# A change to a kernel

A Trainium2 kernel in raw Bass. Each change is traced through the code before it is run; then its result is given, and at the end why.

## The kernel

This version passes the check below. Parts that the changes do not touch are left out, as marked.

~~~python
from contextlib import ExitStack
import concourse.bass as bass
import numpy as np
from concourse import mybir
P = 128
B, S, E = 16, 64, 512
T = B * S
NT = T // P
KC = E // P
H, G, D = 32, 8, 128
J = H // G
GB = 4
NB = G // GB
BW = GB * D
HALF = T // 2
PAIRS = NT // 2
JS = J * S
SC = PAIRS * JS
QB = 32
NQ = SC // QB
# ... lines 21 to 30 left out
Q_SCALE = float(1.0 / np.sqrt(D))
# ... lines 32 to 35 left out
FR = mybir.dt.float32r
# ... lines 37 to 40 left out
def rope_constants():
    inv = np.float32(1.0) / np.float32(THETA) ** (np.arange(0, D, 2, dtype=np.float32) / np.float32(D))
# ... lines 43 to 45 left out
def build(nc, x, ctx_t, pos, mask0, mask1, gate_in, wq0, wq1, wk0, wk1, wv0, wv1, wo0, wo1, router_t, up_t, glu_t, down_t,
# ... lines 47 to 58 left out
    def alloc(where, *buffers):
        return [where.enter_context(nc.sbuf_tensor(n, shape, dt)) for n, shape, dt in buffers]
    with stack:
        ps_q = [stack.enter_context(nc.psum_tensor(f"ps_q{i}", [P, 512], F32)) for i in range(2)]
        ps_s = stack.enter_context(nc.psum_tensor("ps_s", [P, SC], F32))
        ps_b = [stack.enter_context(nc.psum_tensor(f"ps_b{i}", [P, 512], F32)) for i in range(4)]
        ps_h = [ps_s[:, 0:512], ps_s[:, 512:1024]]
        (x_sb, hT_hi, hT_lo, cos_q, sin_q, ident, ones, gates_in, gates, eps_ln, eps_rms, zero_b, ln_buf, ln_stats_sb, ln_mv,
         ln_sd_sb, ln_rs_sb) = alloc(
            stack, ("x_sb", [P, NT, E], F32), ("hT_hi", [P, KC, T], FR), ("hT_lo", [P, KC, T], FR),
            ("cos_q", [P, T], F32), ("sin_q", [P, T], F32), ("ident", [P, P], F32), ("ones", [P, S], F32),
            ("gates_in", [P, 4], F32), ("gates", [P, 4], F32), ("eps_ln", [P, 1], F32), ("eps_rms", [P, 1], F32),
            ("zero_b", [P, 1], F32), ("ln_buf", [P, 2, E], F32), ("ln_stats", [P, NT, 6], F32), ("ln_mv", [P, NT, 2], F32),
            ("ln_sd", [P, NT], F32), ("ln_rs", [P, NT], F32))
        mask_i, = alloc(stack, ("mask_i", [P, 2, PAIRS, 2, QB], I32))
        alloc(stack, ("pad_small", [P, 200], F32))
# ... lines 75 to 78 left out
        with ExitStack() as a:
            kw_first = alloc(a, ("kw_raw0", [P, KC, BW], F32), ("kw_hi0", [P, KC, BW], FR), ("kw_lo0", [P, KC, BW], FR))
        with ExitStack() as a:
            wq_raw, wq_hi, wq_lo = alloc(a, ("wq_raw", [P, KC, J * D], F32), ("wq_hi", [P, KC, J * D], FR), ("wq_lo", [P, KC, J * D], FR))
        with ExitStack() as a:
            u_raw, r_raw, rT_hi, rT_lo, gu1 = alloc(a, ("u_raw", [P, KC, FI], F32), ("r_raw", [P, KC, P], F32), ("rT_hi", [P, KC, P], FR),
                                                    ("rT_lo", [P, KC, P], FR), ("gu1", [P, 2, FH], F32))
        with ExitStack() as a:
            d_raw, = alloc(a, ("d_raw", [P, FT, E], F32))
        with ExitStack() as a:
            l_lg, l_top, l_rep, l_mx, l_ex, l_sum, l_rec, m_T, l_m, mT_hi, mT_lo = alloc(
# ... lines 90 to 92 left out
        alloc(stack, ("region_first", [P, 3 * KC * BW], F32))
        with ExitStack() as here:
            pos_i, pos_f, pos_t, pos_ix = alloc(
                here, ("pos_i", [P, NT], I32), ("pos_f", [P, NT], F32), ("pos_t", [P, NT], F32), ("pos_ix", [P, NT], I32))
            alloc(here, ("pad_pos", [P, 224], F32))
            cT_hi, cT_lo, vs_hi, vs_lo, kw_hi1, kw_lo1, kw_raw1 = alloc(
                here, ("cT_hi", [P, KC, T], FR), ("cT_lo", [P, KC, T], FR), ("vs_hi", [P, NT, BW], FR), ("vs_lo", [P, NT, BW], FR),
                ("kw_hi1", [P, KC, BW], FR), ("kw_lo1", [P, KC, BW], FR), ("kw_raw1", [P, KC, BW], F32))
            kw_raw, kw_hi, kw_lo = pair(kw_first, (kw_raw1, kw_hi1, kw_lo1))
            with ExitStack() as a:
                c_raw, = alloc(a, ("c_raw", [P, KC, T], F32))
            kT_st, = alloc(here, ("kT_st", [P, GB, T], F32))
            with ExitStack() as a:
                rope_rows, = alloc(a, ("rope_rows", [P, NT, 2 * D], F32))
            k_t1, k_t2, k_sq, k_ss = alloc(here, ("k_t1", [P, 2, BW], F32), ("k_t2", [P, 2, BW], F32), ("k_sq", [P, BW], F32),
                                           ("k_ss", [P, 3, GB], F32))
        with ExitStack() as a:
            g_raw, = alloc(a, ("g_raw", [P, KC, FI], F32))
        with ExitStack() as a:
            f_hi, f_lo, sg, gu, hid = alloc(
                a, ("f_hi", [P, 2, KC, P], FR), ("f_lo", [P, 2, KC, P], FR), ("sg", [P, 2, FH], F32), ("gu", [P, 2, FH], F32),
                ("hid", [P, FI], F32))
        with ExitStack() as a:
            a_raw, b_raw, aT_hi, aT_lo, bT_hi, bT_lo = alloc(
                a, ("a_raw", [P, KC, P], F32), ("b_raw", [LM, LO], F32), ("aT_hi", [P, KC, P], FR),
                ("aT_lo", [P, KC, P], FR), ("bT_hi", [LM, LO], FR), ("bT_lo", [LM, LO], FR))
        alloc(stack, ("region_second", [P, 4 * KC * P + 4 * FH + FI], F32))
        with ExitStack() as here:
# ... lines 121 to 133 stand in the diff
                ("qk_in", [P, 2], F32), ("qk_w", [P, 1], F32))
        with ExitStack() as here:
            dT_hi, dT_lo, x_lgT, uT_hi, uT_lo, hdT_hi, hdT_lo = alloc(
                here, ("dT_hi", [P, FT, E], FR), ("dT_lo", [P, FT, E], FR), ("x_lgT", [NX, T], F32), ("uT_hi", [P, KC, FI], FR),
                ("uT_lo", [P, KC, FI], FR), ("hdT_hi", [P, FT, P], FR), ("hdT_lo", [P, FT, P], FR))
            (x_lg, x_ex, x_p, x_top, x_rep, x_w) = alloc(
                here, ("x_lg", [P, NT, NX], F32), ("x_ex", [P, NT, NX], F32), ("x_p", [P, NT, NX], F32), ("x_top", [P, NT, 8], F32),
                ("x_rep", [P, NT, NX], F32), ("x_w", [P, NT, NX], F32))
            alloc(here, ("pad_moe", [P, 576], F32))
            (gT_hi, gT_lo, x_mx, x_sum, x_rec, x_two) = alloc(
                here, ("gT_hi", [P, KC, FI], FR), ("gT_lo", [P, KC, FI], FR), ("x_mx", [P, NT], F32),
# ... lines 145 to 148 left out
        att_signals = {"wq_in": 16 * G, "wo_in": 16 * G, "k_in0": 16 * G, "k_in1": 16 * G, "v_in": 32 * G, "mask_in": 16,
                       "wq_hi": J * G, "wq_lo": J * G, "wo_hi": J * G, "wo_lo": J * G}
        for per_unit, names in ((1, "scored s_turned s_masked mx_part mx_other s_max s_shifted p_exp sm_part sm_other sm_all p_rec "
                                    "p_normed p_turned p_hi p_lo"),
                                (J, "q_done q_rot o_done o_hi o_lo y_done y_added")):
            for name in names.split():
                att_signals[name] = per_unit * units
        ln_signals = {"sd": 2, "rs": 2} | dict.fromkeys(("stats", "moments", "normed", "transposed", "hi", "lo"), NT)
        att = [Stage("att")]
        att.append(Stage("att", att[0], att_signals))
        lns = [Stage("ln")]
# ... lines 160 to 166 left out
        def wide(t, inner):
            return t.unsqueeze(2).to_broadcast([t.shape[0], t.shape[1], inner])
        def three(dst, l_hi, l_lo, r_hi, r_lo, first, last):
            nc.tensor.matmul(dst, l_hi, r_hi, start=first, stop=False)
            nc.tensor.matmul(dst, l_hi, r_lo, start=False, stop=False)
            return nc.tensor.matmul(dst, l_lo, r_hi, start=False, stop=last)
# ... lines 173 to 182 left out
        def ln_sd(act, c, h, parts=HALVES):
            act.wait_ge(*c("moments", parts[h][1]))
            own = slice(*parts[h])
            nc.scalar.activation(ln_sd_sb[:, own], ln_mv[:, own, 1], ACT.Sqrt, bias=eps_ln[:, 0:1]).then_inc(c["sd"], 1)
# ... lines 187 to 190 left out
        def ln_norm(dve, c, i):
# ... lines 192 to 195 left out
            nc.vector.tensor_scalar(ln_buf[:, i % 2, :], x_sb[:, i, :], ln_mv[:, i, 0:1], ln_rs_sb[:, i:i + 1],
                                    ALU.subtract, ALU.mult).then_inc(c["normed"], 1)
        def ln_turn(pe, c, i):
            pe.wait_ge(*c("normed", i + 1))
            if i >= 2:
                pe.wait_ge(*c("lo", i - 1))
# ... lines 202 to 204 left out
        def ln_high(act, c, i):
            act.wait_ge(*c("transposed", i + 1))
            nc.scalar.activation(hT_hi[:, :, i * P:(i + 1) * P], ps_h[i % 2].rearrange("p (k t) -> p k t", k=KC),
                                 ACT.Copy).then_inc(c["hi"], 1)
        def ln_low(dve, c, i):
            dve.wait_ge(*c("hi", i + 1))
            nc.vector.tensor_tensor(hT_lo[:, :, i * P:(i + 1) * P], ps_h[i % 2].rearrange("p (k t) -> p k t", k=KC),
                                    hT_hi[:, :, i * P:(i + 1) * P].bitcast(F32), ALU.subtract).then_inc(c["lo"], 1)
# ... lines 213 to 224 left out
        kv_banks = [ps_q[0], ps_q[1], ps_b[0], ps_b[1]]
# ... lines 226 to 237 left out
        def prep_pool(pool):
# ... lines 239 to 241 left out
            nc.gpsimd.memset(ones[:, :], 1.0).then_inc(c["consts"], 1)
            nc.gpsimd.memset(eps_ln[:, :], EPS).then_inc(c["consts"], 1)
            nc.gpsimd.memset(eps_rms[:, :], D * EPS).then_inc(c["consts"], 1)
# ... lines 245 to 251 left out
        def prep_dve(dve):
# ... lines 253 to 256 left out
            nc.vector.tensor_scalar(pos_t[:, :], pos_f[:, :], 0.0, float(MAX_POS), ALU.is_lt, ALU.mult).then_inc(c["pos_ok"], 1)
# ... lines 258 to 272 left out
        def prep_act(act):
# ... lines 274 to 276 left out
            nc.scalar.activation(ln_sd_sb[:, 0:1], zero_b[:, 0:1], ACT.Sqrt, bias=eps_ln[:, 0:1]).then_inc(c["table"], 1)
            for m in range(2 * KC):
                k, half = m % KC, m // KC
                if half == 0:
                    act.wait_ge(kv[f"first{k}"], 16)
                    nc.scalar.activation(kw_hi[0][:, k, :], kw_raw[0][:, k, :], ACT.Copy).then_inc(kv["w_hi"], 1)
                act.wait_ge(c[f"ctx{m}"], 16)
                own = slice(half * HALF, (half + 1) * HALF)
                nc.scalar.activation(cT_hi[:, k, own], c_raw[:, k, own], ACT.Copy).then_inc(c["ctx_hi"], 1)
        def tables_pe(pe, h):
# ... lines 287 to 291 left out
            for kind in range(2):
                for t in range(PAIRS):
                    last = nc.tensor.transpose(ps_b[2 + kind][:, t * P:(t + 1) * P], rope_rows[:, h * PAIRS + t, kind * D:(kind + 1) * D], ident[:, :])
                last.then_inc(c["tables_t"], 1)
        def tables_act(act, h):
            for kind in range(2):
                act.wait_ge(prep["tables_t"], 2 * h + kind + 1)
                nc.scalar.activation((cos_q, sin_q)[kind][:, h * HALF:(h + 1) * HALF], ps_b[2 + kind][:, :], ACT.Copy).then_inc(prep["tables"], 1)
# ... lines 300 to 302 left out
        def kv_split_wait(eng, n):
            eng.wait_ge(kv["w_hi"], 4 * (n + 1))
            if n:
                eng.wait_ge(kv["w_lo"], 4 * n)
            else:
                eng.wait_ge(kv["w0_lo"], 4)
        def kv_sync_spill(sp, n):
# ... lines 310 to 321 left out
            else:
                v = VALUE_BLOCKS.index(n)
                sp.wait_ge(c["v_hi"], NT * (v + 1))
                sp.wait_ge(c["v_lo"], NT * (v + 1))
                for st, dr in ((vs_hi, v_hi_dram), (vs_lo, v_lo_dram)):
                    for g in range(GB):
                        sp.dma_start(dr[lay, cb * GB + g, :, :].rearrange("p (i d) -> p i d", d=D), st[:, :, g * D:(g + 1) * D].bitcast(F32)).then_inc(c["v_spilled"], 16)
# ... lines 329 to 351 left out
        def kv_consumed(pe, n, i):
            kind, lay, cb = BLOCKS[n]
            if kind == "v":
                pe.wait_ge(kv["v_lo"], NT * VALUE_BLOCKS.index(n) + i + 1)
# ... lines 356 to 375 left out
        def kv_pe(pe):
# ... lines 377 to 386 left out
            for n in range(LATE):
# ... lines 388 to 390 left out
                for i in range(NT) if n else range(4, NT):
# ... lines 392 to 395 left out
                    bank = kv_banks[i % 4]
# ... lines 397 to 414 left out
        def kv_stage_keys(act, cb, i):
# ... lines 416 to 419 left out
            nc.scalar.activation(kT_st[:, :, i * P:(i + 1) * P], ps_b[2 + i % 2].rearrange("p (g t) -> p g t", g=GB),
                                 ACT.Copy).then_inc(c["k_staged1"], 1)
        def kv_values_hi(act, n, i):
# ... lines 423 to 427 left out
            nc.scalar.activation(vs_hi[:, i, :], kv_bank(n, i)[:, :], ACT.Copy).then_inc(c["v_hi"], 1)
        def kv_values_lo(dve, n, i):
            c = kv
            v = VALUE_BLOCKS.index(n)
            dve.wait_ge(c["v_hi"], NT * v + i + 1)
            nc.vector.tensor_tensor(vs_lo[:, i, :], kv_bank(n, i)[:, :], vs_hi[:, i, :].bitcast(F32),
                                    ALU.subtract).then_inc(c["v_lo"], 1)
        def kv_act(act):
            c = kv
            def weights_hi(n):
# ... lines 438 to 441 left out
                for k in range(KC):
                    nc.scalar.activation(kw_hi[w][:, k, :], kw_raw[w][:, k, :], ACT.Copy).then_inc(c["w_hi"], 1)
            def key_norm(cb, n, i):
# ... lines 445 to 447 left out
                nc.scalar.activation(k_sq[:, :], kv_banks[i % 4][:, :], ACT.Square).then_inc(c["k_sq"], 1)
                act.wait_ge(c["k_ssq"], NT * cb + i + 1)
                nc.scalar.activation(k_ss[:, 1, :], k_ss[:, 0, :], ACT.Sqrt, bias=eps_ln[:, 0:1], scale=1.0 / D).then_inc(c["k_rms"], 1)
# ... lines 451 to 501 left out
        def kv_dve(dve):
            c = kv
            half_d = D // 2
            def rotate_key(cb, n, i):
                half = i % 2
                tok = slice(half * HALF, (half + 1) * HALF)
                bank = kv_banks[i % 4]
# ... lines 509 to 513 left out
                nc.vector.tensor_tensor(k_t1[:, i % 2, :], bank[:, :], cos_q[:, tok], ALU.mult).then_inc(c["k_cos"], 1)
                nc.vector.tensor_tensor(k_t2[0:half_d, i % 2, :], bank[half_d:D, :], sin_q[half_d:D, tok], ALU.mult).then_inc(c["k_cos"], 1)
                nc.vector.tensor_tensor(k_t2[half_d:D, i % 2, :], bank[0:half_d, :], sin_q[0:half_d, tok], ALU.mult).then_inc(c["k_read0"], 1)
            def normed_key(cb, n, i):
# ... lines 518 to 526 left out
                nc.vector.tensor_tensor(k_t1[:, i % 2, :].rearrange("p (g d) -> p g d", g=GB), kv_banks[i % 4].rearrange("p (g d) -> p g d", g=GB),
                                        wide(k_ss[:, 2, :], D), ALU.mult).then_inc(c["k_done1"], 1)
            for n in range(LATE):
# ... lines 530 to 532 left out
                for i in range(NT):
                    if kind == "v":
                        kv_values_lo(dve, n, i)
                    elif lay == 0:
# ... lines 537 to 541 left out
                    if n == 2 and i == NT - 1:
                        dve.wait_ge(att[0]["mask_in"], 16)
                        nc.vector.tensor_scalar(offset0[:, :, :, :, :], mask_i[:, :, :, :, :], 0.0, MASKED, ALU.is_equal, ALU.mult).then_inc(att[0]["masks"], 1)
# ... lines 545 to 557 left out
        def att_wq_high(act, lay, g, j):
            c = att[lay]
            act.wait_ge(*c("wq_in", 16 * (g + 1)))
            if not (isinstance(g, int) and g == 0):
                act.wait_ge(*c("q_done", 8 * g - J + j + 1))
            nc.scalar.activation(wq_hi[:, :, j * D:(j + 1) * D], wq_raw[:, :, j * D:(j + 1) * D], ACT.Copy).then_inc(c["wq_hi"], 1)
        def att_wq_low(pool, lay, g, j):
            c = att[lay]
            pool.wait_ge(*c("wq_hi", 4 * g + j + 1))
            nc.gpsimd.tensor_tensor(wq_lo[:, :, j * D:(j + 1) * D], wq_raw[:, :, j * D:(j + 1) * D],
                                    wq_hi[:, :, j * D:(j + 1) * D].bitcast(F32), ALU.subtract).then_inc(c["wq_lo"], 1)
        def att_wq_split(sp, lay, n):
            sp.wait_ge(*att[lay]("wq_hi", 4 * n))
            sp.wait_ge(*att[lay]("wq_lo", 4 * n))
        def first_scores(lay, g, h):
            return lay == 0 and isinstance(g, int) and (g, h) == (0, 1)
        def second_first_scores(lay, g, h):
            return lay == 1 and isinstance(g, int) and (g, h) == (0, 1)
        def last_step(lay, g, h):
            return lay == 1 and isinstance(g, int) and (g, h) == (G - 1, 1)
        def att_mask(eng, lay, u, h):
            c = att[lay]
            if lay == 0:
                if isinstance(u, int) and u == 0:
                    eng.wait_ge(*c("masks", 1))
                eng.wait_ge(*c("s_turned", u + 1))
# ... lines 584 to 590 stand in the diff
        def att_shift(eng, lay, u):
            c = att[lay]
            eng.wait_ge(*c("s_max", u + 1))
            sc = s_sb.rearrange("p (n k) -> p n k", k=QB)
            eng.tensor_tensor(sc, sc, wide(mx_c[:, :], QB), ALU.subtract).then_inc(c["s_shifted"], 1)
        def att_normalise(eng, lay, u):
            c = att[lay]
            eng.wait_ge(*c("p_rec", u + 1))
            pr = p_sb.rearrange("p (n k) -> p n k", k=QB)
            eng.tensor_tensor(pr, pr, wide(p_rec[:, :], QB), ALU.mult).then_inc(c["p_normed"], 1)
        def att_probs_low(eng, lay, u):
            c = att[lay]
            eng.wait_ge(*c("p_hi", u + 1))
            eng.tensor_tensor(p_lo[:, :], pT[:, :], p_hi[:, :].bitcast(F32), ALU.subtract).then_inc(c["p_lo"], 1)
        def att_sync(sp, lay):
# ... lines 606 to 610 left out
            def load_v(g):
                sp.dma_start(v_hi[:, :, :].bitcast(F32), v_hi_dram[lay, g].rearrange("p (i d) -> p i d", d=D)).then_inc(c["v_in"], 16)
                sp.dma_start(v_lo[:, :, :].bitcast(F32), v_lo_dram[lay, g].rearrange("p (i d) -> p i d", d=D)).then_inc(c["v_in"], 16)
# ... lines 614 to 638 left out
            sp.wait_ge(*c("scored", 1))
# ... lines 640 to 642 left out
            def steady(g, wq, k):
                wo_split(g)
                load_wo(g)
                sp.wait_ge(*c("scored", 2 * g))
                load_k(g, 1)
                if k:
                    sp.wait_ge(*c("scored", 2 * g + 1))
# ... lines 650 to 659 left out
        LN_BESIDE = {0: (0, 1), 1: (2, 3), 2: (), 3: ()}
        def att_steps(eng, step):
            step(0, 0, True, False, False, False)
            step(0, 1, True, True, False, True)
            step(1, 0, True, True, True, False)
            step(1, 1, True, True, True, True)
            with eng.Fori(2, G - 1) as g:
                step(g, 0, True, True, True, False)
# ... lines 668 to 705 stand in the diff
                        last = nc.tensor.matmul(ps_s[par * S:(par + 1) * S, t * JS:(t + 1) * JS], kT[:, h, b:b + S], qT[:, h, :, b:b + S],
                                                start=True, stop=True)
                last.then_inc(c["scored"], 1)
            def values(u, h, g):
                pe.wait_ge(*c("p_hi", u + 1))
                pe.wait_ge(*c("p_lo", u + 1))
                pe.wait_ge(*c("v_in", 32 * (g + 1)))
                if not (isinstance(u, int) and u == 0):
                    pe.wait_ge(*c("y_added", 4 * u))
                elif lay == 0:
                    pe.wait_ge(kv["v_lo"], 2 * NT * NB)
                for half in range(2):
                    for tt in range(2):
                        t = 2 * half + tt
                        cols = slice(t * JS, (t + 1) * JS)
                        for n, (v_part, p_part) in enumerate(((v_hi, p_hi), (v_hi, p_lo), (v_lo, p_hi))):
                            for par in range(2):
                                rows = slice(par * S, (par + 1) * S)
                                last = nc.tensor.matmul(ps_b[2 * half + par][:, tt * JS:(tt + 1) * JS], v_part[rows, h * PAIRS + t, :],
# ... lines 725 to 727 left out
            def project_out(u, h, g, t):
# ... lines 729 to 734 left out
                for j in range(J):
                    last = three(ps_b[t][:, :], o_hi[:, t, j, :], o_lo[:, t, j, :], wo_hi[:, j, :], wo_lo[:, j, :], j == 0, j == J - 1)
                last.then_inc(c["y_done"], 1)
            def step(g, h, do_project, do_score, do_finish, next_wq):
                us, up = 2 * g + h - 1, 2 * g + h - 2
                if lay == 0 and isinstance(g, int) and (g, h) == (0, 0):
                    for i in range(3):
                        kv_late_tile(pe, i)
                    for j in range(J):
# ... lines 744 to 757 stand in the diff
                if do_project:
                    if not first_scores(lay, g, h):
                        project(g, h, 1)
                    if at_first:
                        ln_turn(pe, lns[2], PAIRS)
                        ln_turn(pe, lns[2], PAIRS + 1)
                    project(g, h, 2)
                    if at_first:
# ... lines 766 to 771 left out
                for t in range(PAIRS):
                    if second_first_scores(lay, g, h) and t == 1:
                        square_sums(us + 1, 1)
                    if do_finish:
                        project_out(up, h, g - 1, t)
                    if last_step(lay, g, h) and t == 0:
                        square_sums(us + 1, 1)
            if lay == 0:
                pe.wait_ge(*lns[0]("lo", NT))
                pe.wait_ge(kv["k_done1"], NT * NB)
            else:
                pe.wait_ge(*lns[2]("lo", PAIRS))
            att_steps(pe, step)
            last = 2 * G - 1
            score(last, 1, G - 1)
# ... lines 787 to 794 left out
        def att_act(act, lay, beside):
            c = att[lay]
            def wo_high(g, j):
                act.wait_ge(*c("wo_in", 16 * (g + 1)))
                if not (isinstance(g, int) and g == 0):
                    act.wait_ge(*c("y_done", 8 * g))
                nc.scalar.activation(wo_hi[:, j, :], wo_raw[:, j, :], ACT.Copy).then_inc(c["wo_hi"], 1)
            def queries(u, h, j):
# ... lines 803 to 815 stand in the diff
                act.wait_ge(*c("s_shifted", u + 1))
                nc.scalar.activation(p_sb[:, :], s_sb[:, :], ACT.Exp, bias=zero_b[:, 0:1],
                                     scale=1.0 if lay else Q_SCALE).then_inc(c["p_exp"], 1)
            def probs_high(u):
                act.wait_ge(*c("p_turned", u + 1))
                if not (isinstance(u, int) and u == 0):
                    act.wait_ge(*c("o_done", 4 * u))
                nc.scalar.activation(p_hi[:, :], pT[:, :], ACT.Copy).then_inc(c["p_hi"], 1)
            def out_high(u, n):
                half, par = divmod(n, 2)
                act.wait_ge(*c("o_done", 4 * u + n + 1))
                nc.scalar.activation(o_hi[:, 2 * half:2 * half + 2, :, par * S:(par + 1) * S],
                                     ps_b[n].rearrange("p (t j q) -> p t j q", t=2, j=J), ACT.Copy).then_inc(c["o_hi"], 1)
            def step(g, h, do_project, do_score, do_finish, next_wq):
                uq, us, up = 2 * g + h, 2 * g + h - 1, 2 * g + h - 2
                if lay == 0 and isinstance(g, int) and (g, h) == (0, 0):
# ... lines 832 to 837 left out
                if do_score and lay:
                    norms(us)
                if do_finish and h == 0 and not (isinstance(g, int) and g == 1):
                    for j in range(J):
                        wo_high(g - 1, j)
                for j in range(J):
# ... lines 844 to 848 left out
                    if second_first_scores(lay, g, h) and j == 3:
                        exponentials(us)
                    if do_project and lay:
                        queries(uq, h, j)
                        if isinstance(g, int) and (g, h) == (0, 0) and j in (1, 2):
# ... lines 854 to 857 left out
                if do_score and not second_first_scores(lay, g, h):
                    exponentials(us)
                if last_step(lay, g, h):
                    norms(us + 1)
                if next_wq:
                    att_wq_high(act, lay, g + 1, 3)
                if do_score:
                    probs_high(us)
# ... lines 866 to 868 left out
            if lay:
                act.wait_ge(*c("qk_w", 1))
# ... lines 871 to 890 left out
        def att_pool(pool, lay):
# ... lines 892 to 895 left out
            def rotate(u, h, j):
                pool.wait_ge(*c("q_read", 4 * u + j + 1))
                if isinstance(u, int) and (u, j) == (0, 0):
                    pool.wait_ge(kv["k_spilled"], 16 * KEY_SPILLS[4])
                nc.gpsimd.tensor_tensor(qT[:, h, j, :], q_t1[:, j % 2, :], q_t2[:, j % 2, :], ALU.add).then_inc(c["q_rot"], 1)
            def step(g, h, do_project, do_score, do_finish, next_wq):
                uq, us = 2 * g + h, 2 * g + h - 1
# ... lines 903 to 905 left out
                def split(wo, wq):
                    for j in wo if do_finish and h == 0 and not (isinstance(g, int) and g == 1) else ():
# ... lines 908 to 924 left out
                if lay == 0 and isinstance(g, int) and (g, h) == (1, 0):
# ... lines 926 to 932 left out
                    att_shift(pool, lay, us)
                    added(3)
                    att_normalise(pool, lay, us)
                    att_probs_low(pool, lay, us)
# ... lines 937 to 940 left out
                if do_score and lay:
                    att_mask(pool, lay, us, 1 - h)
# ... lines 943 to 945 left out
                if do_score:
                    att_shift(pool, lay, us)
                added(3)
                split((), (2,))
                if do_score:
                    att_normalise(pool, lay, us)
                split((), (3,))
                if do_score:
                    att_probs_low(pool, lay, us)
# ... lines 955 to 965 left out
        def att_dve(dve, lay, beside):
            c = att[lay]
            def rotate(u, h, j):
                n = 4 * u + j
                dve.wait_ge(*c("q_done", n + 1))
                if not (isinstance(u, int) and n < 2):
                    dve.wait_ge(*c("q_rot", n - 1))
                elif n == 0:
                    dve.wait_ge(kv["k_t"], NT * NB)
                tok = slice(h * HALF, (h + 1) * HALF)
                half = D // 2
# ... lines 977 to 1000 stand in the diff
                return last
            def maxima(u):
                dve.wait_ge(*c("s_masked", u + 1))
                nc.vector.tensor_reduce(mx_a[:, :], s_sb.rearrange("p (n k) -> p n k", k=QB), AX, ALU.max).then_inc(c["mx_part"], 1)
                dve.wait_ge(*c("mx_part", u + 1))
                across(mx_b, mx_a).then_inc(c["mx_other"], 1)
                dve.wait_ge(*c("mx_other", u + 1))
                nc.vector.tensor_tensor(mx_c[:, :], mx_a[:, :], mx_b[:, :], ALU.max).then_inc(c["s_max"], 1)
            def sums(u):
                dve.wait_ge(*c("p_exp", u + 1))
                nc.vector.tensor_reduce(sm_a[:, :], p_sb.rearrange("p (n k) -> p n k", k=QB), AX, ALU.add).then_inc(c["sm_part"], 1)
# ... lines 1012 to 1017 left out
            def turn_probs(u):
                dve.wait_ge(*c("p_normed", u + 1))
                if lay == 0 and isinstance(u, int) and u == 0:
                    dve.wait_ge(kv["v_spilled"], 16 * 2 * GB * 2 * NB)
                nc.vector.transpose(pT[:, :], p_sb[:, :]).then_inc(c["p_turned"], 1)
            def out_low(u, n):
                half, par = divmod(n, 2)
                dve.wait_ge(*c("o_hi", 4 * u + n + 1))
                part = (slice(None), slice(2 * half, 2 * half + 2), slice(None), slice(par * S, (par + 1) * S))
                nc.vector.tensor_tensor(o_lo[part], ps_b[n].rearrange("p (t j q) -> p t j q", t=2, j=J),
                                        o_hi[part].bitcast(F32), ALU.subtract).then_inc(c["o_lo"], 1)
            def add_output(u, h, t):
                n = 4 * u + t
                dve.wait_ge(*c("y_done", n + 1))
                if not (isinstance(u, int) and u == 0):
                    dve.wait_ge(*c("y_added", 4 * u))
                i = h * PAIRS + t
                nc.vector.scalar_tensor_tensor(x_sb[:, i, :], ps_b[t][:, :], gates[:, lay:lay + 1], x_sb[:, i, :],
                                               ALU.mult, ALU.add).then_inc(c["y_added"], 1)
            def step(g, h, do_project, do_score, do_finish, next_wq):
                uq, us, up = 2 * g + h, 2 * g + h - 1, 2 * g + h - 2
# ... lines 1039 to 1044 left out
                if first_scores(lay, g, h):
                    rotated(0)
                    rotated(1)
                    turn_scores(us, 1 - h)
                    kv_values_lo(dve, LATE, NT - 1)
                    rotated(2)
                    maxima(us)
                    rotated(3)
                    att_shift(dve, lay, us)
                    rotate(uq + 1, 0, 0)
                    sums(us)
                    att_normalise(dve, lay, us)
                    turn_probs(us)
# ... lines 1058 to 1064 stand in the diff
                    att_shift(dve, lay, us)
                    sums(us)
                    end(0)
                    att_normalise(dve, lay, us)
                    end(1)
                    turn_probs(us)
                    end(2)
                    att_probs_low(dve, lay, us)
                    end(3)
                    return
                if lay == 0 and isinstance(g, int) and (g, h) == (0, 0):
                    for i in range(3):
                        kv_values_lo(dve, LATE, i)
                    for j in range(J):
                        rotated(j)
                        kv_values_lo(dve, LATE, 3 + j)
                    return
# ... lines 1082 to 1088 stand in the diff
                    out_low(up, 0)
                    out_low(up, 1)
                if do_score:
                    maxima(us)
                if do_finish:
                    out_low(up, 2)
                    out_low(up, 3)
                rotated(3)
                end(0)
                if do_score:
                    sums(us)
                end(1)
                end(2)
                if do_score:
                    turn_probs(us)
                end(3)
            if lay:
                dve.wait_ge(*c("qk_in", 16))
                nc.vector.tensor_tensor(qk_w[:, :], qk_in[:, 0:1], qk_in[:, 1:2], ALU.mult).then_inc(c["qk_w"], 1)
                ln_stat(dve, lns[2], NT - 1, lambda i: (moe["x_added"], i + 1))
                ln_rs(dve, lns[2], 1)
                ln_second(dve, lns[2], lambda i: None)
            att_steps(dve, step)
            last, ln = 2 * G - 1, lns[2 * lay + 1]
            added = lambda i: c("y_added", 2 * (G - 1) * PAIRS + i + 1)
# ... lines 1114 to 1121 stand in the diff
            out_low(last - 1, 2)
            out_low(last - 1, 3)
            att_shift(dve, lay, last)
            if lay:
                add_output(last - 1, 0, 0)
                sums(last)
                att_normalise(dve, lay, last)
                turn_probs(last)
# ... lines 1130 to 1185 left out
        def split_parts(m):
            w, n = splits[m]
            raw, hi, lo = {"r": (r_raw, rT_hi, rT_lo), "g": (g_raw, gT_hi, gT_lo), "u": (u_raw, uT_hi, uT_lo), "d": (d_raw, dT_hi, dT_lo)}[w]
            if w == "r":
                return raw[:, :, :], hi[:, :, :], lo[:, :, :]
            if w == "d":
                return raw[:, n, :], hi[:, n, :], lo[:, n, :]
            own = slice(n * P, (n + 1) * P)
            return raw[:, :, own], hi[:, :, own], lo[:, :, own]
        def split_high(act, m):
# ... lines 1196 to 1198 left out
            if m == 0:
                act.wait_ge(*att[0]("scored", 2 * G))
# ... lines 1201 to 1204 left out
            raw, hi, lo = split_parts(m)
            nc.scalar.activation(hi, raw, ACT.Copy).then_inc(moe["w_hi"], 1)
        def split_low(eng, m, done):
            eng.wait_ge(moe["w_hi"], m + 1)
            raw, hi, lo = split_parts(m)
            eng.tensor_tensor(lo, raw, hi.bitcast(F32), ALU.subtract).then_inc(moe[done], 1)
# ... lines 1211 to 1219 left out
        def gated_values(i):
            return gu1 if isinstance(i, int) and i == 1 else gu
        def moe_pe(pe):
            c = moe
            def logits(h):
                pe.wait_ge(*lns[1]("lo", (h + 1) * PAIRS))
                for k in range(KC):
                    last = three(ps_b[2][:, :], rT_hi[:, k, :], rT_lo[:, k, :], hT_hi[:, k, h * HALF:(h + 1) * HALF],
# ... lines 1228 to 1234 left out
            def up(i, r, half, between=None):
# ... lines 1236 to 1238 left out
                if not (isinstance(i, int) and i == 0):
                    pe.wait_ge(c["gu"], 2 * i + half - 1)
                for bank, hi, lo, name in ((ps_q[half], gT_hi, gT_lo, "g_done"), (ps_b[half], uT_hi, uT_lo, "u_done")):
                    for k in range(KC):
                        last = three(bank[:, 0:FH], f_hi[:, r, k, :], f_lo[:, r, k, :], hi[:, k, half * FH:(half + 1) * FH],
                                     lo[:, k, half * FH:(half + 1) * FH], k == 0, k == KC - 1)
# ... lines 1245 to 1247 left out
            def hidden_t(i):
                pe.wait_ge(c["hid"], 2 * i + 2)
                if not (isinstance(i, int) and i == 0):
# ... lines 1251 to 1254 left out
            def down(i, r, between=None):
                pe.wait_ge(c["hdT_lo"], 2 * i + 2)
                if not (isinstance(i, int) and i < 2):
                    pe.wait_ge(c["x_added"], i - 1)
                for n in range(FT):
                    last = three(ps_b[2 + r][:, :], hdT_hi[:, n, :], hdT_lo[:, n, :], dT_hi[:, n, :], dT_lo[:, n, :], n == 0, n == FT - 1)
# ... lines 1261 to 1300 left out
            def last_hidden_t():
                pe.wait_ge(*lns[2]("lo", PAIRS))
# ... lines 1303 to 1308 left out
        def moe_act(act):
            c = moe
            def logits(h):
                act.wait_ge(c["logits"], h + 1)
                nc.scalar.activation(x_lgT[:, h * HALF:(h + 1) * HALF], ps_b[2][0:NX, :], ACT.Copy).then_inc(c["lgT"], 1)
            def silu(i, half):
# ... lines 1315 to 1317 left out
                nc.scalar.activation(sg[:, half, :], ps_q[half][:, 0:FH], ACT.Silu, bias=zero_b[:, 0:1]).then_inc(c["silu"], 1)
            def tokens(i, r):
                if not (isinstance(i, int) and i < 2):
                    act.wait_ge(c["u_done"], 2 * i - 2)
                nc.scalar.activation(f_hi[:, r, :, :], hT_hi[:, :, bass.ts(i, P)].bitcast(F32), ACT.Copy).then_inc(c["f_hi"], 1)
            def hidden_hi(i):
                for b, (n0, n1) in enumerate(((0, 4), (4, FT))):
# ... lines 1325 to 1327 left out
                    nc.scalar.activation(hdT_hi[:, n0:n1, :], ps_h[b][:, 0:(n1 - n0) * P].rearrange("p (n t) -> p n t", t=P),
                                         ACT.Copy).then_inc(c["hdT_hi"], 1)
# ... lines 1330 to 1353 left out
            nc.scalar.activation(x_ex[:, :, :], x_lg[:, :, :], ACT.Exp, bias=zero_b[:, 0:1]).then_inc(c["x_ex"], 1)
# ... lines 1355 to 1374 left out
        def moe_pool(pool):
# ... lines 1376 to 1384 left out
            def weigh(i, half):
# ... lines 1386 to 1389 left out
                nc.gpsimd.tensor_tensor(hid[:, half * FH:(half + 1) * FH].rearrange("p (e n) -> p e n", e=XH),
                                        gated_values(i)[:, half, :].rearrange("p (e n) -> p e n", e=XH), wide(w, INTER), ALU.mult).then_inc(c["hid"], 1)
# ... lines 1392 to 1396 left out
            pool.wait_ge(*lns[1]("lo", PAIRS))
# ... lines 1398 to 1413 left out
        def moe_dve(dve):
            c = moe
            def gated(i, half):
# ... lines 1417 to 1421 left out
                nc.vector.tensor_tensor(gated_values(i)[:, half, :], ps_b[half][:, 0:FH], sg[:, half, :], ALU.mult).then_inc(c["gu"], 1)
# ... lines 1423 to 1427 left out
            def add_output(i, r):
                dve.wait_ge(c["down"], i + 1)
                xi = x_sb[:, bass.ds(i, 1), :].rearrange("p o e -> p (o e)")
                nc.vector.scalar_tensor_tensor(xi, ps_b[2 + r][:, :], gates[:, 2:3], xi, ALU.mult, ALU.add).then_inc(c["x_added"], 1)
# ... lines 1432 to 1452 left out
            nc.vector.tensor_tensor(x_lg[:, :, :], lg, wide(x_mx[:, :], NX), ALU.subtract).then_inc(c["x_lg"], 1)
# ... lines 1454 to 1458 left out
            nc.vector.tensor_tensor(x_p[:, :, :], x_ex[:, :, :], wide(x_rec[:, :], NX), ALU.mult).then_inc(c["route"], 1)
# ... lines 1460 to 1475 left out
            nc.vector.tensor_tensor(x_w[:, :, :], x_p[:, :, :], wide(x_rec[:, :], NX), ALU.mult).then_inc(c["x_w"], 1)
# ... lines 1477 to 1516 left out
        def lora_mid(pe, h):
            pe.wait_ge(*lns[3]("lo", (h + 1) * PAIRS))
# ... lines 1519 to 1537 left out
        def lora_mid_act(act, h):
            act.wait_ge(lora["mid"], h + 1)
            nc.scalar.activation(m_T[:, h * HALF:(h + 1) * HALF], ps_q[h][0:LN, :], ACT.Copy).then_inc(lora["m_T"], 1)
        def lora_beside_act(h, t):
# ... lines 1542 to 1544 left out
            if (h, t) == (0, -1):
                nc.scalar.wait_ge(lora["a_in"], 16)
                nc.scalar.activation(aT_hi[:, :, :], a_raw[:, :, :], ACT.Copy).then_inc(lora["w_hi"], 1)
                nc.scalar.wait_ge(lora["b_in"], 16)
                nc.scalar.activation(bT_hi[:, :], b_raw[:, :], ACT.Copy, scale=LORA_SCALE).then_inc(lora["w_hi"], 1)
# ... lines 1550 to 1590 left out
        def lora_act(act):
            c = lora
            def exponentials(h):
                act.wait_ge(c["l_lg"], 2 * h + 2)
                own = slice(h * PAIRS, (h + 1) * PAIRS)
                nc.scalar.activation(l_ex[:, own, :], l_lg[:, own, 0:LX], ACT.Exp, bias=zero_b[:, 0:1]).then_inc(c["l_ex"], 1)
            def mid_high(h):
                act.wait_ge(c["gated_t"], h + 1)
                nc.scalar.activation(mT_hi[:, h * HALF:(h + 1) * HALF], ps_q[h][0:LM, :], ACT.Copy).then_inc(c["mT_hi"], 1)
# ... lines 1600 to 1608 left out
        def lora_dve(dve):
            c = lora
            steps = 7 + 2 * PAIRS
            def route(h):
# ... lines 1613 to 1629 left out
                nc.vector.tensor_scalar(l_rep[:, own, :], l_rep[:, own, :], TAKEN, -BIG, ALU.is_lt, ALU.mult).then_inc(c["route"], 1)
                nc.vector.tensor_tensor(l_lg[:, own, 0:LX], l_lg[:, own, 0:LX], wide(l_mx[:, own], LX), ALU.subtract).then_inc(c["l_lg"], 1)
# ... lines 1632 to 1634 left out
            def gate(h):
# ... lines 1636 to 1643 left out
                nc.vector.tensor_tensor(l_ex[:, own, :], l_ex[:, own, :], wide(l_rec[:, own], LX), ALU.mult).then_inc(c["route"], 1)
# ... lines 1645 to 1652 left out
            def add_output(i):
                dve.wait_ge(c["delta"], i + 1)
                nc.vector.scalar_tensor_tensor(x_sb[:, i, :], delta_banks[i % 4][:, :], gates[:, 3:4], x_sb[:, i, :],
                                               ALU.mult, ALU.add).then_inc(c["x_added"], 1)
# ... lines 1657 to 1689 left out
        def _(act):
# ... lines 1691 to 1693 left out
            nc.scalar.activation(gates[:, :], gates_in[:, :], ACT.Tanh, bias=zero_b[:, 0:1]).then_inc(prep["gates"], 1)
# ... lines 1695 to 1751 left out
~~~

## The check

Each version is built for the chip and then run in the instruction-level simulator with its race detector on. The run must end, and the outputs must be finite and agree with the reference within bounds. A version can fail by a data race, a semaphore race, a deadlock, NaN or inf, wrong values, a read of memory that it has not written, or a refusal by the build. The simulator fills memory that was never written with NaN and refuses most reads of bytes that still belong to an earlier tile.

## Change 1, to the kernel above

~~~diff
--- before.py
+++ after.py
@@ -121,13 +121,14 @@
             wo_hi, wo_lo, o_hi, o_lo, wo_raw = alloc(
                 here, ("wo_hi", [P, J, E], FR), ("wo_lo", [P, J, E], FR), ("o_hi", [P, PAIRS, J, P], FR), ("o_lo", [P, PAIRS, J, P], FR),
                 ("wo_raw", [P, J, E], F32))
-            pT, p_hi, p_lo, v_hi, v_lo, r_q, s_sb, p_sb = alloc(
+            pT, p_hi, p_lo, v_hi, v_lo, r_pad, s_sb, p_sb = alloc(
                 here, ("pT", [P, SC], F32), ("p_hi", [P, SC], FR), ("p_lo", [P, SC], FR), ("v_hi", [P, NT, D], FR), ("v_lo", [P, NT, D], FR),
-                ("r_q", [P, SC], F32), ("s_sb", [P, SC], F32), ("p_sb", [P, SC], F32))
+                ("r_pad", [P, SC - SC // 2 - 2 * NQ], F32), ("s_sb", [P, SC], F32), ("p_sb", [P, SC], F32))
             kT, qT = alloc(here, ("kT", [P, 2, HALF], F32), ("qT", [P, 2, J, HALF], F32))
             with ExitStack() as a:
                 q_t1, q_t2 = alloc(a, ("q_t1", [P, 2, HALF], F32), ("q_t2", [P, 2, HALF], F32))
             q_sq, = alloc(here, ("q_sq", [P, J, HALF], F32))
+            r_t, r_s, r_q = alloc(here, ("r_t", [P, SC // 2], F32), ("r_s", [P, NQ], F32), ("r_q", [P, NQ], F32))
             mx_a, mx_b, mx_c, sm_a, sm_b, sm_c, p_rec, mask1_sb, qk_in, qk_w = alloc(
                 here, ("mx_a", [P, NQ], F32), ("mx_b", [P, NQ], F32), ("mx_c", [P, NQ], F32), ("sm_a", [P, NQ], F32),
                 ("sm_b", [P, NQ], F32), ("sm_c", [P, NQ], F32), ("p_rec", [P, NQ], F32), ("mask1_sb", [P, 2, QB], F32),
@@ -584,7 +585,7 @@
                 sc = s_sb.rearrange("p (t j n) -> p t j n", t=PAIRS, j=J)
                 m = offset0[:, h, :, :, :].rearrange("p t a k -> p t (a k)").unsqueeze(2).to_broadcast([P, PAIRS, J, S])
             else:
-                eng.wait_ge(*c("s_turned", u + 1))
+                eng.wait_ge(*c("s_scaled", u + 1))
                 sc = s_sb.rearrange("p (n k) -> p n k", k=S)
                 m = mask1_sb.rearrange("p a k -> p (a k)").unsqueeze(1).to_broadcast([P, PAIRS * J, S])
             eng.tensor_tensor(sc, sc, m, ALU.add).then_inc(c["s_masked"], 1)
@@ -668,38 +669,45 @@
                 step(g, 1, True, True, True, True)
             step(G - 1, 0, True, True, True, False)
             step(G - 1, 1, True, True, True, False)
+        def query_bank(lay, h, j):
+            return ps_q[(h + 1 + j) % 2 if lay else j % 2]
+        def sums_bank(h):
+            return ps_q[(h + 1) % 2]
         def att_pe(pe, lay, beside):
             c = att[lay]
             def project(g, h, j):
-                n = 4 * (2 * g + h) + j
+                u = 2 * g + h
+                n = 4 * u + j
                 if h == 0:
                     pe.wait_ge(*c("wq_hi", 4 * g + j + 1))
                     pe.wait_ge(*c("wq_lo", 4 * g + j + 1))
-                if not (isinstance(g, int) and n < 2):
-                    pe.wait_ge(*c("q_rot" if lay else "q_read", n - 1))
+                if lay == 0:
+                    if not (isinstance(g, int) and n < 2):
+                        pe.wait_ge(*c("q_read", n - 1))
+                elif j == 1:
+                    if not (isinstance(g, int) and u == 0):
+                        pe.wait_ge(*c("ssq_t", u))
+                elif not (isinstance(g, int) and n == 0):
+                    pe.wait_ge(*c("q_rot", n if j == 0 else n - 1))
+                bank = query_bank(lay, h, j)
                 for k in range(KC):
-                    last = three(ps_q[j % 2][:, :], wq_hi[:, k, j * D:(j + 1) * D], wq_lo[:, k, j * D:(j + 1) * D],
+                    last = three(bank[:, :], wq_hi[:, k, j * D:(j + 1) * D], wq_lo[:, k, j * D:(j + 1) * D],
                                  hT_hi[:, k, h * HALF:(h + 1) * HALF], hT_lo[:, k, h * HALF:(h + 1) * HALF], k == 0, k == KC - 1)
                 last.then_inc(c["q_done"], 1)
             def square_sums(u, h):
                 pe.wait_ge(*c("q_sq", 4 * u + 4))
-                if isinstance(u, int) and u == 0:
-                    pe.wait_ge(*lns[2]("lo", NT))
-                else:
-                    pe.wait_ge(*c("s_scaled", u))
-                for t in range(PAIRS):
-                    for par in range(2):
-                        b = (2 * t + par) * S
-                        last = nc.tensor.matmul(ps_s[par * S:(par + 1) * S, t * JS:(t + 1) * JS], ones[:, :], q_sq[:, :, b:b + S],
-                                                start=True, stop=True)
+                pe.wait_ge(*c("q_rot", 4 * u + 3))
+                squares = q_sq.rearrange("p j (t c q) -> p c t j q", t=PAIRS, c=4)
+                for k in range(4):
+                    last = nc.tensor.matmul(sums_bank(h)[k * QB:(k + 1) * QB, :], ones[:, 0:QB], squares[:, k], start=True, stop=True)
                 last.then_inc(c["ssq"], 1)
             def score(u, h, g):
                 pe.wait_ge(*c("q_rot", 4 * u + 4))
                 pe.wait_ge(*c(f"k_in{h}", 16 * (g + 1)))
-                if lay:
-                    pe.wait_ge(*c("r_ln", u + 1))
-                elif not (isinstance(u, int) and u == 0):
+                if not (isinstance(u, int) and u == 0):
                     pe.wait_ge(*c("s_turned", u))
+                elif lay:
+                    pe.wait_ge(*lns[2]("lo", NT))
                 for t in range(PAIRS):
                     for par in range(2):
                         b = (2 * t + par) * S
@@ -744,14 +752,16 @@
                         project(g, h, j)
                         kv_late_tile(pe, 3 + j)
                     return
-                if do_score and lay and not (isinstance(g, int) and (g, h) == (1, 0)):
-                    square_sums(us, 1 - h)
+                if do_score and lay:
+                    if not (isinstance(g, int) and (g, h) == (1, 0)):
+                        square_sums(us, 1 - h)
+                    score(us, 1 - h, g if h else g - 1)
                 at_first = lay and isinstance(g, int) and (g, h) == (0, 0)
                 if do_project:
                     project(g, h, 0)
                 if first_scores(lay, g, h):
                     project(g, h, 1)
-                if do_score:
+                if do_score and lay == 0:
                     score(us, 1 - h, g if h else g - 1)
                 if first_scores(lay, g, h):
                     kv_late_tile(pe, NT - 1)
@@ -803,13 +813,14 @@
                 act.wait_ge(*c("q_done", 4 * u + j + 1))
                 if j == 0 and not (isinstance(u, int) and u == 0):
                     act.wait_ge(*c("ssq", u))
-                nc.scalar.activation(q_sq[:, j, :], ps_q[j % 2][:, :], ACT.Square).then_inc(c["q_sq"], 1)
-                nc.scalar.activation(qT[:, h, j, :], ps_q[j % 2][:, :], ACT.Copy, scale=qk_w[:, 0:1]).then_inc(c["q_rot"], 1)
+                bank = query_bank(lay, h, j)
+                nc.scalar.activation(q_sq[:, j, :], bank[:, :], ACT.Square).then_inc(c["q_sq"], 1)
+                nc.scalar.activation(qT[:, h, j, :], bank[:, :], ACT.Copy, scale=qk_w[:, 0:1]).then_inc(c["q_rot"], 1)
             def norms(u):
-                act.wait_ge(*c("ssq", u + 1))
+                act.wait_ge(*c("ssq_all", u + 1))
                 if not (isinstance(u, int) and u == 0):
                     act.wait_ge(*c("s_scaled", u))
-                nc.scalar.activation(r_q[:, :], ps_s[:, :], ACT.Ln, bias=eps_rms[:, 0:1]).then_inc(c["r_ln"], 1)
+                nc.scalar.activation(r_q[:, :], r_s[:, :], ACT.Ln, bias=eps_rms[:, 0:1]).then_inc(c["r_ln"], 1)
                 act.wait_ge(*c("r_ln", u + 1))
                 nc.scalar.activation(r_q[:, :], r_q[:, :], ACT.Exp, bias=zero_b[:, 0:1], scale=-0.5).then_inc(c["r_q"], 1)
             def exponentials(u):
@@ -977,24 +988,29 @@
                 nc.vector.tensor_tensor(q_t1[:, j % 2, :], ps_q[j % 2][:, :], cos_q[:, tok], ALU.mult).then_inc(c["q_cos"], 1)
                 nc.vector.tensor_tensor(q_t2[0:half, j % 2, :], ps_q[j % 2][half:D, :], sin_q[half:D, tok], ALU.mult).then_inc(c["q_cos"], 1)
                 nc.vector.tensor_tensor(q_t2[half:D, j % 2, :], ps_q[j % 2][0:half, :], sin_q[0:half, tok], ALU.mult).then_inc(c["q_read"], 1)
-            def scale_scores(u):
+            def turn_scores(u, h):
                 dve.wait_ge(*c("scored", u + 1))
-                dve.wait_ge(*c("r_q", u + 1))
-                if isinstance(u, int) and u == 2 * G - 1:
-                    dve.wait_ge(*c("p_turned", u))
-                nc.vector.tensor_tensor(p_sb[:, :], ps_s[:, :], r_q[:, :], ALU.mult).then_inc(c["s_scaled"], 1)
-            def turn_scores(u, h):
-                src = ps_s[:, :]
-                if lay == 0:
-                    dve.wait_ge(*c("scored", u + 1))
-                else:
-                    if not (isinstance(u, int) and u == 2 * G - 1):
-                        scale_scores(u)
-                    dve.wait_ge(*c("s_scaled", u + 1))
-                    src = p_sb[:, :]
-                nc.vector.transpose(s_sb[:, :], src).then_inc(c["s_turned"], 1)
+                nc.vector.transpose(s_sb[:, :], ps_s[:, :]).then_inc(c["s_turned"], 1)
                 if lay == 0:
                     att_mask(dve, lay, u, h)
+            def turn_sums(u, h):
+                dve.wait_ge(*c("ssq", u + 1))
+                nc.vector.transpose(r_t[:, :], sums_bank(h)[:, :]).then_inc(c["ssq_t"], 1)
+                dve.wait_ge(*c("ssq_t", u + 1))
+                if not (isinstance(u, int) and u == 0):
+                    dve.wait_ge(*c("r_ln", u))
+                sums_of = r_t.rearrange("p (n q) -> p n q", q=QB)
+                for k in range(4):
+                    for qh in range(2):
+                        src = 2 * (k // 2) + qh
+                        last = nc.vector.tensor_copy(r_s.rearrange("p (n a) -> p n a", a=2)[k * QB:(k + 1) * QB, :, qh],
+                                                     sums_of[src * QB:(src + 1) * QB, :, 0])
+                last.then_inc(c["ssq_all"], 1)
+            def scale_scores(u):
+                dve.wait_ge(*c("r_q", u + 1))
+                dve.wait_ge(*c("s_turned", u + 1))
+                sc = s_sb.rearrange("p (n k) -> p n k", k=QB)
+                nc.vector.tensor_tensor(sc, sc, wide(r_q[:, :], QB), ALU.mult).then_inc(c["s_scaled"], 1)
             def across(dst, src):
                 for k in range(4):
                     last = nc.vector.tensor_copy(dst[k * QB:(k + 1) * QB, :], src[(k ^ 1) * QB:((k ^ 1) + 1) * QB, :])
@@ -1058,7 +1074,9 @@
                     att_probs_low(dve, lay, us)
                     return
                 if second_first_scores(lay, g, h):
+                    turn_sums(us, 1 - h)
                     turn_scores(us, 1 - h)
+                    scale_scores(us)
                     dve.wait_ge(*c("mask_in", 16))
                     att_mask(dve, lay, us, 1 - h)
                     maxima(us)
@@ -1082,7 +1100,11 @@
                 if lay or not (isinstance(g, int) and (g, h) == (1, 0)):
                     rotated(0)
                 if do_score:
+                    if lay:
+                        turn_sums(us, 1 - h)
                     turn_scores(us, 1 - h)
+                    if lay:
+                        scale_scores(us)
                 rotated(1)
                 rotated(2)
                 if do_finish:
@@ -1114,8 +1136,10 @@
             if lay == 0:
                 beside(0, -2)
             else:
+                turn_sums(last, 1)
+            turn_scores(last, 1)
+            if lay:
                 scale_scores(last)
-            turn_scores(last, 1)
             out_low(last - 1, 0)
             out_low(last - 1, 1)
             maxima(last)
~~~

### Trace

1. Hunks in order.
 - Alloc: `r_q [P, SC]` becomes `r_pad [P, SC - SC//2 - 2*NQ]`. New `r_t [P, SC//2]`, `r_s [P, NQ]`, `r_q [P, NQ]` come after `q_sq`.
 - `att_mask`, lay 1: waits `s_scaled` instead of `s_turned`.
 - PE: `query_bank`, `sums_bank`, new `project` waits, `square_sums` into `ps_q`, `score` waits `s_turned`.
 - PE step: lay 1 `score` moves ahead of `project(g,h,0)`.
 - ACT: `queries` reads `query_bank`; `norms` reads `r_s` after `ssq_all`.
 - DVE: `turn_scores` direct from PSUM, `turn_sums`, `scale_scores` in place on `s_sb`; three call sites.

2. Sizes. PAIRS = 4, JS = 256, SC = 1024, NQ = 32, HALF = 512. `r_pad` = 1024-512-64 = 448 words; `r_t`+`r_s`+`r_q` = 512+32+32 = 576. The sum is 1024, the old `r_q`, so the total is unchanged. `s_sb` through `q_sq` move down by 576 words, and `mx_a` onward stay put. Could the shift bring an overlay into conflict? `q_t1`, `q_t2` are in a nested ExitStack that closes, so `q_sq` (2048 words) starts at their base and overlays them (2048 words); that relation is the same. Overlays from the earlier kv region (`pT`, `kT`, `qT`, with waits on `k_spilled`, `v_spilled`) are a matter of addresses: the moved `s_sb`, `p_sb`, `kT`, `qT` sit 2304 bytes lower.

3. Is that lower position guarded against the `here` stack of the K/V stage? Compute offsets in words from the shared region base after `region_first` (3*4*512 = 6144). K/V: pos 8*4 = 32, pad 224, so 256; `cT_hi` 4096 to 4352, `cT_lo` to 8448, `vs_hi` 8*512 to 12544, `vs_lo` to 16640, `kw_hi1` to 18688, `kw_lo1` to 20736, `kw_raw1` to 22784, `kT_st` 4*1024 to 26880, `k_t1` to 27904, `k_t2` to 28928, `k_sq` to 29440, `k_ss` 12 more. Attention starts after `region_second` 4*4*128+4*FH+FI, whose FH and FI are not printed; with FI = 2*FH it is 2048+6*FH. FT chunks of 128 with splits (0,4),(4,FT) suggest FI near 768 or 1024. Take FI = 1024, FH = 512: 5120, then wo 3*2048 = 6144 and o 2*2048 = 4096, giving 15360; `pT` to 16384, `p_hi` to 17408, `p_lo` to 18432, `v_hi` to 19456, `v_lo` to 20480, old `r_q` to 21504, `s_sb` to 22528, `p_sb` to 23552, `kT` to 24576, `qT` to 28672, `q_t1` to 29696. New: `s_sb` 20928 to 21952, `p_sb` to 22976, `kT` to 24000, `qT` to 28096, `q_t` to 30144. In that layout `s_sb` lies on `kw_raw1` both times, `kT` and `qT` on `kT_st` partly, `q_t1` now from 28096 overlaps `k_t2` (27904 to 28928) instead of from 28672. `p_sb` before 22528 to 23552 touched `kT_st`; now it touches it less. `q_t1` first write waits `k_t` = NT*NB (n == 0), the same guard by which the old overlap was closed; `k_t` counts transposes of the layer-1 key tiles, after `k_t1`/`k_t2` are read. `qT` rotates wait `k_spilled`. `kw_raw1` reads end with the last weight splits, before late tiles. The offsets depend on an omitted constant, so this stays a small residue.

4. Banks. `ps_q0` and `ps_q1` each 512 words, one bank. Lay 1 `query_bank(h,j)`: h=0: j0 bank 1, j1 bank 0, j2 bank 1, j3 bank 0. h=1: j0 bank 0, j1 bank 1, j2 bank 0, j3 bank 1. `sums_bank(0)` = bank 1, `sums_bank(1)` = bank 0. Sums of u (half h): last two projections of h=0 are j2 bank 1, j3 bank 0; sums go in bank 1, whose last user is j2, n = 4u+2, read by queries finishing `q_rot` 4u+3. `square_sums` waits `q_rot` 4u+3 and `q_sq` 4u+4, so bank 1 is free. Next, u+1 with h=1: j0 bank 0, last user j3 of u; `project` waits `q_rot` >= n = 4(u+1), the j3 read: closed. j1 bank 1 holds sums of u; waits `ssq_t` >= u' = u+1, meaning sums of u transposed: closed. j2 bank 0, waits `q_rot` n-1 = 4u'+1, j0 read: closed. j3 waits 4u'+2: j1 read. All consistent. u=0: j0 no wait, j1 no wait, as u == 0.

5. At lay 1 start are `ps_q` banks free of MoE readers? Old j0 used bank 0 and j1 bank 1 with no wait either; only the swap is new. `lns[2]("lo", PAIRS)` precedes, following MoE `x_added` for tiles, after which gate and silu reads of earlier tiles are done. Last MoE tiles read `ps_q[half]` by silu for tile 7; `last_hidden_t` on PE waits `lns[2]` lo. PE itself waits `hid` 2i+2 for hidden_t of the last tile, after silu of both halves. Both banks are thus behind that PE wait, so swapping is harmless.

6. `square_sums` layout. `q_sq.rearrange("p j (t c q) -> p c t j q", t=4, c=4)`: 512 = 4*4*32, q = 32. `squares[:, k]` is [P, t, j, q] = 4*4*32 = 512 columns, into 32 partitions of `sums_bank` with `ones[:, 0:QB]` (S=64 wide). Output start partitions 0, 32, 64, 96: legal column tiles. Dtypes F32 both. Grouping: t, j, q not mergeable, three free dims plus partition: within 4-D. `start=True` each on its own quadrant, so no clearing across groups.

7. Transpose. `r_t` = 32x32 block transpose of [128, 512]: row k*32+q, column block n=(t,j), 32 columns each holding the same sum (rows equal). So `sums_of[src*32+q, n, 0]` = sum at c=src, n=(t,j), token t*128+src*32+q. Scores: `ps_s[par*64 + key, t*256 + j*64 + query]` from `qT[:, h, :, b:b+S]`, b=(2t+par)*64. After `transpose`, `s_sb` partition p in quadrant k (par = k//2, key half k%2), column block n in 0..31 of 32: block n is (t, j, qh), the row holds query qh*32+q', the 32 columns hold keys. So `s_sb[k*32+q', n*32+key]` needs r at token (2t+par)*64 + qh*32 + q' = t*128 + (2*par+qh)*32+q', c = 2*(k//2)+qh. Code: `src = 2*(k//2)+qh`, `r_s` view "p (n a)" a=2, index qh, n=16 values of (t,j). `sums_of` has 16 blocks. It matches exactly.

8. Cross-quadrant `tensor_copy` has a single input, as `across` has; not two SBUF inputs in different quadrants. Waits: `r_t` ready by `ssq_t` >= u+1; eight copies share one increment on the last. Do readers on ACT see all eight? The Vector queue is strict FIFO by the Trainium skill's TensorE page, yet the same-engine visibility caveat exists; `across` uses the same form, four copies and one increment, and the consumer is on DVE. A completion increment on the last covers in-order earlier completions. Write-after-read of `r_s` against ACT Ln of u-1: waits `r_ln` >= u: closed. Is `r_t` overwritten by turn u+1 while copies of u still read it? The new transpose waits `ssq` u+2; WAR on one engine. `ssq_all` of u is consumed through `r_q`, and `scale_scores` waits `r_q` u+1, so copies of u have completed and are observed.

9. `r_q` overwrite: `norms` waits `s_scaled` >= u: closed; the Exp waits `r_ln` u+1. `r_s` is first written by `turn_sums` in full, 4*2 copies. `eps_rms` is added to the sum as before.

10. `scale_scores` in place on `s_sb` after `s_turned`; mask waits `s_scaled`. `turn_scores(u)` overwrites `s_sb`: prior readers are Exp of u-1, completed before DVE `sums(u-1)` waiting `p_exp`. Old code relied on that too. `p_sb` is no longer scratch.

11. PE `score(u)` overwrites `ps_s`, waits `s_turned` u; first waits `lns[2] lo NT`, since `ps_h` is in `ps_s`. u=0 is scored at (0,1): does `ln_turn` for PAIRS, PAIRS+1 at (0,0) go on before, and are tiles 6, 7 turned before this score? In `step(0,1)` the score now precedes `project(0,1,0)`. The old `square_sums(0)` for u=0 waited `lns[2] lo NT` at the same head of the step, so tiles 6 and 7 were already issued in (0,0). But `lo` of NT must be made by DVE prior to things depending on score; the old wait sat at the same place. `square_sums` waits `q_sq` 4 and `q_rot` 3, satisfied by ACT in (0,0).

12. Deadlock check around (1,0), us=1: `second_first_scores` (0,1) does `square_sums(us+1 = 1, 1)` at t==1, after `project(0,1,3)`: `sums_bank(1)` = bank 0. Then (1,0): only `score(1)`, waits `q_rot` 8 and `s_turned` 1. `project(1,0,0)`: bank 1, last used by u=1 j3: waits `q_rot` 8. j1: bank 0, waits `ssq_t` 2. DVE turn_sums(1) at (1,0): `rotated(0)` precedes; lay 1 rotated is in an omitted line, possibly an LN or no-op in lay 1, as ACT makes `q_rot`. ACT step (1,0) does `norms(us)` at its start, waiting `ssq_all` 2 from DVE; DVE needs `ssq`, `scored` and `r_ln`. PE `score(1)` waits `s_turned` 1. DVE `turn_sums(1)` waits `r_ln` 1. No cycle. DVE at (0,1): `turn_sums(0)` needs `ssq` 1; ACT at (0,1) starts with `norms(0)`, waits `ssq_all` 1, then queries 4..7; j=0 waits `ssq` 1. PE project(0,1,1) waits `ssq_t` 1. Fine.

13. Tail. `last_step` (7,1): at t==0 `square_sums(us+1 = 15, 1)`, waits `q_rot` 63, bank 0; ACT `norms(15)` after `exponentials(14)`. It waits `ssq_all` 16, given by DVE `turn_sums(15)` only after att_steps end. ACT then does `probs_high(14)` after `norms(15)`, which sits behind it: order is exponentials, `norms(us+1)`, then `probs_high(us)`. So `p_hi` 15 needs `ssq_all` 16. DVE step (7,1) ends with `turn_probs(14)` and `end(3)`; `end` in lay 1 with do_finish is presumably `add_output(up, ., t)`, up=13, waiting `y_done` from `project_out(13,...)`. PE `project_out(13)` needs `o_hi`, `o_lo` of 13. PE t loop: `project_out(13,t=0)`, `square_sums(15)`, then t=1..3; does values(14) come earlier in that step, waiting `p_hi` 15? Values is called in omitted lines.

14. That placement decides. Tail shows `out_low(last-1, ...)` on DVE after `turn_scores(last)`, and `add_output(last-1)` later, so values(14) is consumed after att_steps; in a step out_low(up) follows values(up), so values(14) is issued in the tail. In the step, values(up=13) waits `p_hi` 14 from the previous step. So PE reaches `square_sums(15)` without `p_hi` 15, DVE ends on y of 13, then `turn_sums(15)` gives `ssq_all` 16, then ACT goes on. `turn_sums(15)` waits `r_ln` 15, from `norms(14)` at the step's start. Pool's `att_probs_low(14)` waits `p_hi` 15 later; DVE `turn_probs(14)` needs `p_normed`, before that. No cycle.

15. `turn_scores(15)` waits `scored` 16: PE tail `score(last,1,G-1)` comes first after att_steps, waiting `s_turned` 15. `s_sb` of 14 was last read by Exp 14, before `sums(14)`. Then `scale_scores(15)` waits `r_q` 16. Closed.

16. Semaphore names: `ssq_t`, `ssq_all` must exist for lay 1; the stage with lay-1 signals comes from `att_signals` and the left-out lines. The shown dict lacks `ssq`, `r_ln`, `r_q`, `qk_in`, `q_sq`, also `q_read`, so names absent from it are evidently handled without entries: it holds running totals for the second object built over `att[0]`, so lay-1-only names need none.

17. Weighing. Bank rotation, layout and tail close on printed lines. The riskiest new access is `project(g,h,1)` writing over the sums bank, closed by `pe.wait_ge(*c("ssq_t", u))`. Residue lies in the 2304-byte shift over K/V overlays. The forecast is a pass.

Verdict before the run: it passes the check (chance of passing: 77 in 100).

### Result

The version failed with a data race.

~~~text
RaceCondition: Single-core race (core 0)
WRITE(s_sb) without proper synchronization with prior op READ(kw_lo1) which is PE instruction #959, but this WRITE is only synchronized with PE instructions through #948.
Prior Instruction I-3336 :  PE Matmult out=[dt.float32@ps_b3_set:[[512, 128], [1, 512]]] in=[dt.float32r@kw_lo1_set+1536:[[2048, 128], [1, 512]], dt.float32r@cT_hi_set+3968:[[4096, 128], [1, 128]]] start_tensor_calc=False stop_tensor_calc=False tile_size=(128, 128) tile_position=(0, 0) 
Current Instruction I-6996 : DVE StreamTranspose wait:S[att_scored]>=1 out=[dt.float32@s_sb_set:[[1024, 128], [1, 1024]]] in=[dt.float32@ps_s_set:[[1024, 128], [1, 1024]]]  update:S[att_s_turned]++1
~~~

## Trying a fix

DVE's first `turn_scores` of layer 0 writes `s_sb` after `att_scored` >= 1, which covers PE only through #948. PE #959 still reads `kw_lo1`: offset 1536 and `cT_hi` offset 3968 = 3*1024 + 7*128 name k = 3, tile 7, so it is `kv_late_tile(pe, NT - 1)`, issued after `score`. The new allocation has 448 words of `r_pad` where `r_q` had 1024, so `s_sb`, `p_sb`, `kT`, `qT`, `q_t1`, `q_t2` and `q_sq` slide down 576 words, and `s_sb` now meets `kw_lo1`. Step 3 placed it on `kw_raw1` alone. The repair here restores all those addresses. Since 448 + 512 + 32 + 32 = 1024, the three new buffers fit in the old slot, used only in layer 1.

~~~diff
--- before.py
+++ after.py
@@ -122,12 +122,12 @@
                 here, ("wo_hi", [P, J, E], FR), ("wo_lo", [P, J, E], FR), ("o_hi", [P, PAIRS, J, P], FR), ("o_lo", [P, PAIRS, J, P], FR),
                 ("wo_raw", [P, J, E], F32))
-            pT, p_hi, p_lo, v_hi, v_lo, r_pad, s_sb, p_sb = alloc(
+            pT, p_hi, p_lo, v_hi, v_lo, r_pad, r_t, r_s, r_q, s_sb, p_sb = alloc(
                 here, ("pT", [P, SC], F32), ("p_hi", [P, SC], FR), ("p_lo", [P, SC], FR), ("v_hi", [P, NT, D], FR), ("v_lo", [P, NT, D], FR),
-                ("r_pad", [P, SC - SC // 2 - 2 * NQ], F32), ("s_sb", [P, SC], F32), ("p_sb", [P, SC], F32))
+                ("r_pad", [P, SC - SC // 2 - 2 * NQ], F32), ("r_t", [P, SC // 2], F32), ("r_s", [P, NQ], F32),
+                ("r_q", [P, NQ], F32), ("s_sb", [P, SC], F32), ("p_sb", [P, SC], F32))
             kT, qT = alloc(here, ("kT", [P, 2, HALF], F32), ("qT", [P, 2, J, HALF], F32))
             with ExitStack() as a:
                 q_t1, q_t2 = alloc(a, ("q_t1", [P, 2, HALF], F32), ("q_t2", [P, 2, HALF], F32))
             q_sq, = alloc(here, ("q_sq", [P, J, HALF], F32))
-            r_t, r_s, r_q = alloc(here, ("r_t", [P, SC // 2], F32), ("r_s", [P, NQ], F32), ("r_q", [P, NQ], F32))
             mx_a, mx_b, mx_c, sm_a, sm_b, sm_c, p_rec, mask1_sb, qk_in, qk_w = alloc(
                 here, ("mx_a", [P, NQ], F32), ("mx_b", [P, NQ], F32), ("mx_c", [P, NQ], F32), ("sm_a", [P, NQ], F32),
~~~

Every buffer from `s_sb` on returns to its address in the passing version, and the space total stays the same. Only `r_t`, `r_s` and `r_q` take bytes of the old `r_q`, first written in layer 1 behind `ssq`, after PE has passed the key, value and MoE matmuls. The remaining risk is a fault that the early race hid in layer 1, such as the new bank rotation or the sums layout; the trace's steps 4 and 7 hold for those. Chance of passing: 86 in 100.

The patched version passed the check.

The run confirms that returning `s_sb` and the buffers after it to their old addresses cures the race; no check is quieted. No order is added, and the change keeps its bank rotation, sums and new scaling. Whether a wait for `s_sb` alone would do is not shown: the message names `s_sb` only, and no run tried such a wait. The patched version was not run on a chip.

## Why change 1 failed

A first write to reused SBUF has to be ordered after the last reader of what lay there before. That follows from engines running in parallel with only semaphores between them. Before the change the 1024 words of the old `r_q` kept `s_sb` clear of `kw_lo1`, so `scored` did not have to cover the late tile.

A chip would be harmed too (not run). The Trainium skill's architecture page says that unsynchronised access to the same memory is a real hazard. The transpose could overwrite weights still feeding the late value tile.

The trace in hindsight. Step 3 went wrong. It took "FI = 1024, FH = 512", concluded "`s_sb` lies on `kw_raw1` both times", and step 17 left the shift as a residue.

The printed sizes likely bound FI, whose value is left out. With FI = 2·FH, `u_raw`, `r_raw`, `rT_hi`, `rT_lo` and `gu1` need 5·FI + 1536 words. The `region_first` reservation is 6144, and FI = 1024 would need 6656, so FT is likely at most 7. For FT = 7, FI = 896, `s_sb` starts at 21120 before the change and at 20544 after it, below the 20736 end of `kw_lo1`. FT = 6 gives 20736 and 20160: clear before, overlapping after.

Step 3 also never set the first write of `s_sb` against PE order. Step 10 considered only the readers of the buffer's own previous contents (Exp of u-1), not what lay at its address before its first write. Step 17 then named `project(g,h,1)` writing over the sums bank the riskiest new access. The bank, layout and tail steps (4, 6, 7, 13 to 15) stand: the patched version keeps those lines and passes.

To carry over. When a change resizes or moves a buffer in an overlaid SBUF region, recompute the addresses of every later buffer and check each one's first writer against the last reader or writer of what lay there, including work queued after the awaited signal.
